# Conditional gated MLP, then shared plus two routed experts per sample

A Trainium2 kernel in raw Bass, and a series of changes to it. Each change is traced through the code, then its result is given.

For each sample the kernel computes a layer-0 gated MLP with the top expert, adds the residual, and then a shared expert plus two weighted routed experts. Weights and activations are split into high parts by the scalar engine and low parts by the vector engine, and the tensor engine forms each product in three passes. The SP queue loads raw blocks into single or paired buffers and reloads them when `s_tr` or `s_w_lo` says the data has been consumed. Layer-0 operands pass through seven transposed batches per sample, six of them through the two `turned` buffers. Each engine but GpSimd, which only does setup, runs its own prologue, a loop over samples and a last sample, and the engines are ordered against each other only by counting semaphores.

## The inputs

The reference program's inputs, by name, type and shape:

~~~text
x: float32 [16, 256, 256]
cond_8: float32 [16, 8]
L0_cond_W_up: float32 [8, 512, 256]
L0_cond_b_up: float32 [8, 512]
L0_cond_W_gate: float32 [8, 512, 256]
L0_cond_b_gate: float32 [8, 512]
L0_cond_W_down: float32 [8, 256, 512]
L0_cond_b_down: float32 [8, 256]
L1_cond_skill_gate: float32 [8, 256, 1024]
L1_cond_skill_up: float32 [8, 256, 1024]
L1_cond_skill_down: float32 [8, 1024, 256]
L1_cond_shared_gate: float32 [256, 1024]
L1_cond_shared_up: float32 [256, 1024]
L1_cond_shared_down: float32 [1024, 256]
~~~

## The kernel

This version passes the check below.

~~~python
from contextlib import ExitStack
import concourse.bass as bass
from concourse import mybir
P = 128
ALU = mybir.AluOpType
ACT = mybir.ActivationFunctionType
F32 = mybir.dt.float32
F32R = mybir.dt.float32r
I32 = mybir.dt.int32
U32 = mybir.dt.uint32
NUM_MOE_LAYERS = 12
MIX = 1.0 / NUM_MOE_LAYERS
PLAN = [("S", 0), ("S", 1), ("A", 0), ("A", 1), ("S", 2), ("A", 2), ("A", 3),
        ("L", 0), ("L", 1), ("B", 0), ("B", 1), ("S", 3), ("B", 2), ("B", 3)]
LAST_PLAN = [step for step in PLAN if step[0] != "L"]
NPOS = len(PLAN)
LAG = 2
GATE, UP, DOWN = range(3)
PIECES = 12
SPLIT_AT = {0: [2], 1: [3], 2: [4], 3: [5], 5: [6], 6: [7], 7: [8], 8: [9], 9: [10], 10: [11], 11: [12]}
LAST_SPLIT_AT = {0: [2], 1: [3], 2: [4], 3: [5], 4: [6], 5: [7], 6: [8], 7: [9], 8: [10], 9: [11]}
AHEAD = 1
SHARED_PIECES = 6
BLK = 32
X_BATCH, UP_BATCH, GATE_BATCH, DOWN_BATCH = 0, 1, 3, 5
BATCHES = 7
BATCH_AT = {0: 0, 1: 1, 2: 2, 3: 3, 4: 4, 6: 5, 7: 6}
def kernel_body(
    nc: bass.Bass,
    x: bass.AP,
    cond: bass.AP,
    up0_w: bass.AP,
    up0_b: bass.AP,
    gate0_w: bass.AP,
    gate0_b: bass.AP,
    down0_w: bass.AP,
    down0_b: bass.AP,
    skill_gate: bass.AP,
    skill_up: bass.AP,
    skill_down: bass.AP,
    shared_gate: bass.AP,
    shared_up: bass.AP,
    shared_down: bass.AP,
    out: bass.AP,
):
    B, S, D = x.shape
    E, H = up0_b.shape
    I = shared_gate.shape[1]
    SC, DC, HC = S // P, D // P, H // P
    HALF = I // 2
    IC = HALF // P
    assert (SC, DC, HC, IC) == (2, 2, 4, 4) and cond.shape == (B, E) and E == 8
    Q = P // BLK
    DQ, HQ = D // Q, H // Q
    def position(b, j):
        return 2 + NPOS * b + j
    def piece(b, m):
        return SHARED_PIECES + PIECES * b + m
    def batch(s, i):
        return BATCHES * s + i
    ctx = ExitStack()
    with ctx:
        def sb(name, shape, dt=F32):
            return ctx.enter_context(nc.sbuf_tensor(name, shape, dt))
        def bank(name, shape):
            return ctx.enter_context(nc.psum_tensor(name, shape, F32))
        def sem(name):
            return ctx.enter_context(nc.semaphore(name))
        ident = sb("ident", [P, P])
        ones = sb("ones", [B, P])
        logits = sb("logits", [B, E])
        top = sb("top", [B, 8])
        top_at = sb("top_at", [B, 8], U32)
        neg_max = sb("neg_max", [B, 1])
        exps = sb("exps", [B, 8])
        exp_sum = sb("exp_sum", [B, 1])
        exp_inv = sb("exp_inv", [B, 1])
        probs = sb("probs", [B, 2])
        pair_sum = sb("pair_sum", [B, 1])
        pair_inv = sb("pair_inv", [B, 1])
        pair_w = sb("pair_w", [B, 2])
        pair_w2 = sb("pair_w2", [B, 2])
        choice = sb("choice", [B, 2])
        choice_diag = sb("choice_diag", [B, B, 2])
        weight = sb("weight", [B, 2])
        weight_diag = sb("weight_diag", [B, B, 2])
        route = sb("route", [P, B, 2])
        expert = sb("expert", [P, B, 2], I32)
        bias_rows = sb("bias_rows", [E * HC, 2, P])
        bias_down_rows = sb("bias_down_rows", [E, D])
        bias_up = sb("bias_up", [P, E * HC])
        bias_gate = sb("bias_gate", [P, E * HC])
        bias_down = sb("bias_down", [P, E * DC])
        x_raw = sb("x_raw", [P, S // BLK, DQ])
        up0_raw = sb("up0_raw", [P, H // BLK, DQ])
        gate0_raw = sb("gate0_raw", [P, H // BLK, DQ])
        down0_raw = sb("down0_raw", [P, D // BLK, HQ])
        turned = [sb(f"turned{r}", [P, H]) for r in range(2)]
        xT = sb("xT", [P, DC, S])
        xT_hi, xT_lo = sb("xT_hi", [P, DC, S], F32R), sb("xT_lo", [P, DC, S], F32R)
        up0_hi, up0_lo = sb("up0_hi", [P, DC, H], F32R), sb("up0_lo", [P, DC, H], F32R)
        gate0_hi, gate0_lo = sb("gate0_hi", [P, DC, H], F32R), sb("gate0_lo", [P, DC, H], F32R)
        down0_hi, down0_lo = sb("down0_hi", [P, HC, D], F32R), sb("down0_lo", [P, HC, D], F32R)
        x1T = sb("x1T", [P, DC, S])
        x1_hi, x1_lo = sb("x1_hi", [P, DC, S], F32R), sb("x1_lo", [P, DC, S], F32R)
        raw = [[sb(f"raw{r}_{k}", [P, DC * HALF]) for k in ("gate", "up", "down")] for r in range(2)]
        w_hi = [[sb(f"w_hi{r}_{k}", [P, DC * HALF], F32R) for k in ("gate", "up", "down")] for r in range(4)]
        w_lo = [[sb(f"w_lo{r}_{k}", [P, DC * HALF], F32R) for k in ("gate", "up", "down")] for r in range(4)]
        act_out = sb("act_out", [P, 2, 2, S])
        hidden = sb("hidden", [P, 2, 2, S])
        h_hi = [sb(f"h_hi{r}", [P, 2, S], F32R) for r in range(2)]
        h_lo = [sb(f"h_lo{r}", [P, 2, S], F32R) for r in range(2)]
        y = sb("y", [P, SC, D])
        gate_ps = [bank(f"gate_ps{r}", [P, 2, S]) for r in range(2)]
        up_ps = [bank(f"up_ps{r}", [P, 2, S]) for r in range(2)]
        sum0_ps = [bank(f"sum0_ps{r}", [P, 512]) for r in range(2)]
        out_ps = [bank(f"out_ps{r}", [P, 512]) for r in range(2)]
        s_ident0 = sem("ident_zeroed")
        s_ident = sem("ident_ready")
        s_cond = sem("cond_loaded")
        s_bias = sem("bias_loaded")
        s_chain = sem("vector_chain")
        s_top = sem("top_ready")
        s_exp = sem("exps_ready")
        s_diag = sem("choice_diag_ready")
        s_spread = sem("choices_spread")
        s_wdiag = sem("weight_diag_ready")
        s_wspread = sem("weights_spread")
        s_expert = sem("experts_ready")
        s_biasT = sem("bias_transposed")
        s_x = sem("x_loaded")
        s_w0 = [sem(f"layer0_{k}_loaded") for k in ("gate", "up", "down")]
        s_raw = [[sem(f"raw{r}_{k}_loaded") for k in ("gate", "up", "down")] for r in range(2)]
        s_tr = sem("batch_transposed")
        s_tr_hi = sem("batch_hi_ready")
        s_tr_lo = sem("batch_lo_ready")
        s_w_hi = sem("piece_hi_ready")
        s_w_lo = sem("piece_lo_ready")
        s_gu = sem("gate_up_done")
        s_act = sem("act_done")
        s_mul = sem("hidden_done")
        s_h_hi = sem("hidden_hi_ready")
        s_h_lo = sem("hidden_lo_ready")
        s_down = sem("down_done")
        s_act_c0 = sem("last_act_chunk0_done")
        s_mul_c0 = sem("last_hidden_chunk0_done")
        s_h_hi_c0 = sem("last_hidden_chunk0_hi_ready")
        s_h_lo_c0 = sem("last_hidden_chunk0_lo_ready")
        s_x1T = sem("x1T_ready")
        s_x1_hi = sem("x1_hi_ready")
        s_x1_lo = sem("x1_lo_ready")
        s_free = [sem(f"out_bank{r}_read") for r in range(2)]
        s_out = sem("out_stored")
        def half_of(kind, k):
            return k // 2 + (2 if kind == "S" else 0)
        def chunk(r, kind, dc, ic):
            c = dc * HALF + ic * P
            return w_hi[r][kind][:, c:c + P], w_lo[r][kind][:, c:c + P]
        def raw_order(t, kind):
            return t[:, :].rearrange("p (k a c) -> p k c a", c=DC, a=P) if kind == DOWN else t[:, :]
        def split_view(t, kind):
            return t[:, :].rearrange("p (k c a) -> p k c a", c=DC, a=P) if kind == DOWN else t[:, :]
        def sum_cols(sc):
            return out_ps[sc][:, 0:D].rearrange("p (c a) -> p c a", c=DC)
        def y_cols(sc):
            return y[:, sc, :].rearrange("p (a c) -> p c a", c=DC)
        def batch_views(i):
            flat = "p a b -> p (a b)"
            if i == X_BATCH:
                return tuple(t[:, :, :].rearrange(flat) for t in (xT, xT_hi, xT_lo))
            t = turned[i % 2]
            if i < GATE_BATCH:
                return t[:, :], up0_hi[:, i - UP_BATCH, :], up0_lo[:, i - UP_BATCH, :]
            if i < DOWN_BATCH:
                return t[:, :], gate0_hi[:, i - GATE_BATCH, :], gate0_lo[:, i - GATE_BATCH, :]
            k = 2 * (i - DOWN_BATCH)
            return (t[:, :].rearrange("p (k a c) -> p k c a", c=DC, a=P),
                    down0_hi[:, k:k + 2, :].rearrange("p k (c a) -> p k c a", c=DC),
                    down0_lo[:, k:k + 2, :].rearrange("p k (c a) -> p k c a", c=DC))
        def loop(eng, count):
            return nc.Fori(0, count, engines=(eng.engine,), hint_back_edge=True)
        block = ctx.enter_context(nc.Block())
        @block.sync
        def _(sp):
            out_rows = out.rearrange("b (c p) d -> b p c d", c=SC)
            x_blocks = x.rearrange("b (n r) (q k) -> b q r n k", r=BLK, q=Q)
            layer0_blocks = [gate0_w.rearrange("e (n r) (q k) -> e q r n k", r=BLK, q=Q),
                             up0_w.rearrange("e (n r) (q k) -> e q r n k", r=BLK, q=Q),
                             down0_w.rearrange("e (n r) (q k) -> e q r n k", r=BLK, q=Q)]
            layer0_raw = [gate0_raw, up0_raw, down0_raw]
            skill_rows = [skill_gate.rearrange("e (p c) i -> e p c i", p=P),
                          skill_up.rearrange("e (p c) i -> e p c i", p=P),
                          skill_down.rearrange("e (c p) d -> e p c d", p=P)]
            shared_rows = [shared_gate.rearrange("(p c) i -> p c i", p=P),
                           shared_up.rearrange("(p c) i -> p c i", p=P),
                           shared_down.rearrange("(c p) d -> p c d", p=P)]
            def raw_view(r, kind):
                return raw[r][kind][:, :].rearrange("p (c n) -> p c n", c=(IC if kind == DOWN else DC))
            def load_blocks(raw, blocks, at, loaded):
                for q in range(Q):
                    sp.dma_start(raw[q * BLK:(q + 1) * BLK, :, :],
                                 blocks[bass.ds(at, 1), q].rearrange("o r n k -> (o r) n k")).then_inc(loaded, 16)
            def load_x(s):
                load_blocks(x_raw, x_blocks, s, s_x)
            def load_layer0(kind, e):
                load_blocks(layer0_raw[kind], layer0_blocks[kind], e, s_w0[kind])
            def load_piece(m, e):
                h, kind = m // 3, m % 3
                k = h % 2
                rows = skill_rows[kind][bass.ds(e, 1)].rearrange("o p c n -> (o p) c n")
                part = rows[:, k * IC:(k + 1) * IC, :] if kind == DOWN else rows[:, :, k * HALF:(k + 1) * HALF]
                sp.dma_start(raw_view(h % 2, kind), part).then_inc(s_raw[h % 2][kind], 16)
            def pick(s, choice_no):
                return sp.value_load(expert[0:1, bass.ds(s, 1), choice_no:choice_no + 1].rearrange("p a b -> p (a b)"),
                                     min_val=0, max_val=E - 1)
            sp.dma_start(logits[:, :], cond[:, :]).then_inc(s_cond, 16)
            load_x(0)
            for k, bias in enumerate((up0_b, gate0_b)):
                for q in range(Q):
                    sp.dma_start(bias_rows[:, k, q * BLK:(q + 1) * BLK],
                                 bias.rearrange("e (q c r) -> q e c r", q=Q, c=HC)[q]).then_inc(s_bias, 16)
            sp.dma_start(bias_down_rows[:, :], down0_b[:, :]).then_inc(s_bias, 16)
            sp.dma_start(raw_view(0, GATE), shared_rows[GATE][:, :, 0:HALF]).then_inc(s_raw[0][GATE], 16)
            sp.wait_ge(s_expert, 1)
            e_a = pick(0, 0)
            for kind in (UP, GATE, DOWN):
                load_layer0(kind, e_a)
            sp.dma_start(raw_view(0, UP), shared_rows[UP][:, :, 0:HALF]).then_inc(s_raw[0][UP], 16)
            sp.dma_start(raw_view(0, DOWN), shared_rows[DOWN][:, 0:IC, :]).then_inc(s_raw[0][DOWN], 16)
            for kind in (GATE, UP):
                sp.dma_start(raw_view(1, kind), shared_rows[kind][:, :, HALF:I]).then_inc(s_raw[1][kind], 16)
            sp.dma_start(raw_view(1, DOWN), shared_rows[DOWN][:, IC:2 * IC, :]).then_inc(s_raw[1][DOWN], 16)
            e_next = pick(1, 0)
            sp.wait_ge(s_tr, batch(0, X_BATCH) + 1)
            load_x(1)
            sp.wait_ge(s_w_lo, 1)
            load_piece(0, e_a)
            for kind, last in ((UP, UP_BATCH + 1), (GATE, GATE_BATCH + 1)):
                sp.wait_ge(s_tr, batch(0, last) + 1)
                load_layer0(kind, e_next)
            for m in (1, 2):
                sp.wait_ge(s_w_lo, m + 1)
                load_piece(m, e_a)
            sp.wait_ge(s_tr, batch(0, DOWN_BATCH + 1) + 1)
            load_layer0(DOWN, e_next)
            for m in range(3, 6):
                sp.wait_ge(s_w_lo, m + 1)
                load_piece(m, e_a)
            e_b = pick(0, 1)
            for m in (6, 7):
                sp.wait_ge(s_w_lo, piece(0, m - 6) + 1)
                load_piece(m, e_b)
            def store(b):
                sp.wait_ge(s_free[0], b + 2)
                sp.wait_ge(s_free[1], b + 2)
                sp.dma_start(out_rows[bass.ds(b, 1)].rearrange("o p c d -> (o p) c d"), y[:, :, :]).then_inc(s_out, 16)
            def rest_of_b(b):
                e = pick(b, 1)
                for m in range(8, PIECES):
                    sp.wait_ge(s_w_lo, piece(b, m - 6) + 1)
                    load_piece(m, e)
            def sample(b, layer0):
                rest_of_b(b)
                if layer0:
                    e0 = pick(b + 2, 0)
                    sp.wait_ge(s_tr, batch(b + 1, X_BATCH) + 1)
                    load_x(b + 2)
                    sp.wait_ge(s_tr, batch(b + 1, UP_BATCH + 1) + 1)
                    load_layer0(UP, e0)
                    sp.wait_ge(s_tr, batch(b + 1, GATE_BATCH + 1) + 1)
                    load_layer0(GATE, e0)
                    sp.wait_ge(s_tr, batch(b + 1, DOWN_BATCH + 1) + 1)
                    load_layer0(DOWN, e0)
                e_first = pick(b + 1, 0)
                for m in range(6):
                    sp.wait_ge(s_w_lo, piece(b, m + 6) + 1)
                    load_piece(m, e_first)
                e_second = pick(b + 1, 1)
                sp.wait_ge(s_w_lo, piece(b + 1, 0) + 1)
                load_piece(6, e_second)
                store(b)
                sp.wait_ge(s_w_lo, piece(b + 1, AHEAD) + 1)
                load_piece(7, e_second)
            with loop(sp, B - 2) as b:
                sample(b, True)
            sample(B - 2, False)
            rest_of_b(B - 1)
            store(B - 1)
            sp.wait_ge(s_out, 16 * (B + 1))
        @block.gpsimd
        def _(pool):
            pool.sem_inc(s_out, 16)
            nc.gpsimd.memset(ident[:, :], 0.0).then_inc(s_ident0, 1)
            nc.gpsimd.memset(ones[:, :], 1.0).then_inc(s_ident, 1)
            pool.wait_ge(s_ident0, 1)
            nc.gpsimd.affine_select(out=ident[:, :], in_=ident[:, :], compare_op=ALU.not_equal, fill=1.0,
                                    base=0, pattern=[[-1, P]], channel_multiplier=1).then_inc(s_ident, 1)
        @block.scalar
        def _(act):
            def split_hi(b, m, place, nth):
                h, kind = m // 3 % 4, m % 3
                act.wait_ge(s_raw[h % 2][kind], 16 * nth)
                nc.scalar.activation(split_view(w_hi[place][kind], kind), raw_order(raw[h % 2][kind], kind),
                                     ACT.Copy).then_inc(s_w_hi, 1)
            def split_hi_shared(m):
                split_hi(0, m, 2 + m // 3, 1)
            def split_hi_routed(b, m):
                if m >= PIECES:
                    b, m = b + 1, m - PIECES
                split_hi(b, m, m // 3 % 2, 2 * b + m // 6 + 2)
            def transposed_hi(s, i):
                act.wait_ge(s_tr, batch(s, i) + 1)
                turned_cols, hi, _ = batch_views(i)
                nc.scalar.activation(hi, turned_cols, ACT.Copy).then_inc(s_tr_hi, 1)
            def activate(n, r, kind, k, e):
                act.wait_ge(s_gu, n + 1)
                if kind == "L":
                    for c in range(2):
                        ins = nc.scalar.activation(act_out[:, r, c, :], up_ps[r][:, c, :], ACT.Silu,
                                                   bias=bias_up[:, bass.ds(e * HC + 2 * k + c, 1)])
                    ins.then_inc(s_act, 1)
                else:
                    nc.scalar.activation(act_out[:, r, :, :].rearrange("p a b -> p (a b)"),
                                         gate_ps[r][:, :, :].rearrange("p a b -> p (a b)"),
                                         ACT.Gelu_apprx_tanh).then_inc(s_act, 1)
            def hidden_hi(n, r, used=True):
                act.wait_ge(s_mul, n + 1)
                if used:
                    act.wait_ge(s_down, n - 1)
                nc.scalar.activation(h_hi[r][:, :, :].rearrange("p a b -> p (a b)"),
                                     hidden[:, r, :, :].rearrange("p a b -> p (a b)"), ACT.Copy).then_inc(s_h_hi, 1)
            def last_activate(n, r):
                act.wait_ge(s_gu, n + 1)
                for c, done in enumerate((s_act_c0, s_act)):
                    nc.scalar.activation(act_out[:, r, c, :], gate_ps[r][:, c, :],
                                         ACT.Gelu_apprx_tanh).then_inc(done, 1)
            def last_hidden_hi(n, r, b):
                act.wait_ge(s_down, n - 1)
                act.wait_ge(s_mul_c0, b + 1)
                nc.scalar.activation(h_hi[r][:, 0, :], hidden[:, r, 0, :], ACT.Copy).then_inc(s_h_hi_c0, 1)
                act.wait_ge(s_mul, n + 1)
                nc.scalar.activation(h_hi[r][:, 1, :], hidden[:, r, 1, :], ACT.Copy).then_inc(s_h_hi, 1)
            def next_x1_hi(s):
                act.wait_ge(s_x1T, s + 1)
                nc.scalar.activation(x1_hi[:, :, :].rearrange("p a b -> p (a b)"),
                                     x1T[:, :, :].rearrange("p a b -> p (a b)"), ACT.Copy).then_inc(s_x1_hi, 1)
            def evacuate(b, n_last):
                act.wait_ge(s_down, n_last + 1)
                act.wait_ge(s_out, 16 * (b + 1))
                nc.scalar.activation(y_cols(0), sum_cols(0), ACT.Copy).then_inc(s_free[0], 1)
            def pick(s):
                return act.value_load(expert[0:1, bass.ds(s, 1), 0:1].rearrange("p a b -> p (a b)"),
                                      min_val=0, max_val=E - 1)
            act.wait_ge(s_top, 1)
            nc.scalar.activation(exps[:, :], top[:, :], ACT.Exp, bias=neg_max[:, 0:1],
                                 accum_out=exp_sum[:, 0:1]).then_inc(s_exp, 1)
            transposed_hi(0, X_BATCH)
            split_hi_shared(0)
            act.wait_ge(s_expert, 1)
            e0 = pick(0)
            for i in range(1, BATCHES):
                transposed_hi(0, i)
            nc.scalar.preload_act_table(ACT.Silu)
            split_hi_shared(1)
            split_hi_shared(2)
            act.wait_ge(s_free[1], 1)
            activate(0, 0, "L", 0, e0)
            hidden_hi(0, 0, used=False)
            activate(1, 1, "L", 1, e0)
            hidden_hi(1, 1, used=False)
            for m in range(3, 5):
                split_hi_shared(m)
            next_x1_hi(0)
            split_hi_shared(5)
            split_hi_routed(0, 0)
            nc.scalar.preload_act_table(ACT.Gelu_apprx_tanh)
            with loop(act, B - 1) as b:
                e0 = pick(b + 1)
                split_hi_routed(b, AHEAD)
                for j, (kind, k) in enumerate(PLAN[:-1]):
                    n = position(b, j)
                    activate(n, j % 2, kind, k, e0)
                    hidden_hi(n, j % 2)
                    if j in BATCH_AT:
                        transposed_hi(b + 1, BATCH_AT[j])
                    for m in SPLIT_AT.get(j, ()):
                        split_hi_routed(b, m)
                n, r = position(b, NPOS - 1), (NPOS - 1) % 2
                last_activate(n, r)
                next_x1_hi(b + 1)
                last_hidden_hi(n, r, b)
                evacuate(b, n)
            b = B - 1
            split_hi_routed(b, AHEAD)
            for j, (kind, k) in enumerate(LAST_PLAN[:-1]):
                n = position(b, j)
                activate(n, j % 2, kind, k, None)
                hidden_hi(n, j % 2)
                for m in LAST_SPLIT_AT.get(j, ()):
                    split_hi_routed(b, m)
            n, r = position(b, len(LAST_PLAN) - 1), (len(LAST_PLAN) - 1) % 2
            last_activate(n, r)
            last_hidden_hi(n, r, b)
            evacuate(b, n)
        @block.vector
        def _(dve):
            def split_lo(m, place, number):
                h, kind = m // 3 % 4, m % 3
                dve.wait_ge(s_w_hi, number + 1)
                nc.vector.tensor_tensor(split_view(w_lo[place][kind], kind), raw_order(raw[h % 2][kind], kind),
                                        split_view(w_hi[place][kind], kind).bitcast(F32),
                                        ALU.subtract).then_inc(s_w_lo, 1)
            def split_lo_shared(m):
                split_lo(m, 2 + m // 3, m)
            def split_lo_routed(b, m):
                if m >= PIECES:
                    b, m = b + 1, m - PIECES
                split_lo(m, m // 3 % 2, piece(b, m))
            def transpose_batch(s, i):
                if i == X_BATCH:
                    dve.wait_ge(s_x, 16 * Q * (s + 1))
                    dst = xT[:, :, :].rearrange("p c (n r) -> p c n r", r=BLK)
                    src = x_raw[:, :, :].rearrange("p n (a c) -> p c n a", c=DC)
                elif i < DOWN_BATCH:
                    kind, dc = (UP, i - UP_BATCH) if i < GATE_BATCH else (GATE, i - GATE_BATCH)
                    dve.wait_ge(s_w0[kind], 16 * Q * (s + 1))
                    raw0 = up0_raw if kind == UP else gate0_raw
                    dst = turned[i % 2][:, :].rearrange("p (c q r) -> p q c r", c=HC, q=Q)
                    src = raw0[:, :, :].rearrange("p (q c) (a k) -> p k q c a", q=Q, k=DC)[:, dc]
                else:
                    dve.wait_ge(s_w0[DOWN], 16 * Q * (s + 1))
                    k = 2 * (i - DOWN_BATCH)
                    dst = turned[i % 2][:, :].rearrange("p (c n r) -> p c n r", c=2, r=BLK)
                    src = down0_raw[:, :, k * BLK:(k + 2) * BLK].rearrange("p n (c a) -> p c n a", c=2)
                nc.vector.transpose(dst, src).then_inc(s_tr, 1)
            def transposed_lo(s, i):
                dve.wait_ge(s_tr_hi, batch(s, i) + 1)
                turned_cols, hi, lo = batch_views(i)
                nc.vector.tensor_tensor(lo, turned_cols, hi.bitcast(F32), ALU.subtract).then_inc(s_tr_lo, 1)
            def multiply(n, r, kind, k, b, e):
                dve.wait_ge(s_act, n + 1)
                flat = "p a b -> p (a b)"
                if kind == "L":
                    for c in range(2):
                        ins = nc.vector.scalar_tensor_tensor(
                            out=hidden[:, r, c, :], in0=gate_ps[r][:, c, :],
                            scalar=bias_gate[:, bass.ds(e * HC + 2 * k + c, 1)], in1=act_out[:, r, c, :],
                            op0=ALU.add, op1=ALU.mult)
                    ins.then_inc(s_mul, 1)
                elif kind == "S":
                    nc.vector.tensor_tensor(hidden[:, r, :, :].rearrange(flat), up_ps[r][:, :, :].rearrange(flat),
                                            act_out[:, r, :, :].rearrange(flat), ALU.mult).then_inc(s_mul, 1)
                else:
                    nc.vector.scalar_tensor_tensor(
                        out=hidden[:, r, :, :].rearrange(flat), in0=act_out[:, r, :, :].rearrange(flat),
                        scalar=route[:, bass.ds(b, 1), "AB".index(kind):"AB".index(kind) + 1].rearrange(flat),
                        in1=up_ps[r][:, :, :].rearrange(flat), op0=ALU.mult, op1=ALU.mult).then_inc(s_mul, 1)
            def hidden_lo(n, r):
                dve.wait_ge(s_h_hi, n + 1)
                flat = "p a b -> p (a b)"
                nc.vector.tensor_tensor(h_lo[r][:, :, :].rearrange(flat), hidden[:, r, :, :].rearrange(flat),
                                        h_hi[r][:, :, :].rearrange(flat).bitcast(F32), ALU.subtract).then_inc(s_h_lo, 1)
            def last_multiply(n, r, b):
                for c, (ready, value, done) in enumerate(((s_act_c0, b + 1, s_mul_c0), (s_act, n + 1, s_mul))):
                    dve.wait_ge(ready, value)
                    nc.vector.scalar_tensor_tensor(
                        out=hidden[:, r, c, :], in0=act_out[:, r, c, :],
                        scalar=route[:, bass.ds(b, 1), 1:2].rearrange("p a b -> p (a b)"),
                        in1=up_ps[r][:, c, :], op0=ALU.mult, op1=ALU.mult).then_inc(done, 1)
            def last_hidden_lo(n, r, b):
                for c, (ready, value, done) in enumerate(((s_h_hi_c0, b + 1, s_h_lo_c0), (s_h_hi, n + 1, s_h_lo))):
                    dve.wait_ge(ready, value)
                    nc.vector.tensor_tensor(h_lo[r][:, c, :], hidden[:, r, c, :], h_hi[r][:, c, :].bitcast(F32),
                                            ALU.subtract).then_inc(done, 1)
            def next_x1T(s, n, e):
                dve.wait_ge(s_down, n + 1)
                for dc in range(DC):
                    ins = nc.vector.scalar_tensor_tensor(
                        out=x1T[:, dc, :], in0=sum0_ps[dc][:, 0:S],
                        scalar=bias_down[:, bass.ds(e + dc * E, 1)],
                        in1=xT[:, dc, :], op0=ALU.add, op1=ALU.add)
                ins.then_inc(s_x1T, 1)
            def next_x1_lo(s):
                dve.wait_ge(s_x1_hi, s + 1)
                flat = "p a b -> p (a b)"
                nc.vector.tensor_tensor(x1_lo[:, :, :].rearrange(flat), x1T[:, :, :].rearrange(flat),
                                        x1_hi[:, :, :].rearrange(flat).bitcast(F32), ALU.subtract).then_inc(s_x1_lo, 1)
            def evacuate(b, n_last):
                dve.wait_ge(s_down, n_last + 1)
                dve.wait_ge(s_out, 16 * (b + 1))
                nc.vector.tensor_copy(y_cols(1), sum_cols(1)).then_inc(s_free[1], 1)
            def pick(s):
                return dve.value_load(expert[0:1, bass.ds(s, 1), 0:1].rearrange("p a b -> p (a b)"),
                                      min_val=0, max_val=E - 1)
            links = [0]
            def chained(ins):
                links[0] += 1
                ins.then_inc(s_chain, 1)
                dve.wait_ge(s_chain, links[0])
            dve.wait_ge(s_cond, 16)
            chained(nc.vector.max(top[:, :], logits[:, :]))
            nc.vector.tensor_scalar(neg_max[:, :], top[:, 0:1], -1.0, None, ALU.mult).then_inc(s_top, 1)
            chained(nc.vector.max_index(top_at[:, :], top[:, :], logits[:, :]))
            chained(nc.vector.tensor_copy(choice[:, :], top_at[:, 0:2]))
            def diagonal(dst, src):
                return nc.vector.tensor_tensor(dst[:, :, :],
                                               src[:, :].rearrange("p (o c) -> p o c", o=1).to_broadcast([B, B, 2]),
                                               ident[0:B, 0:B].rearrange("p (b o) -> p b o", o=1).to_broadcast([B, B, 2]),
                                               ALU.mult)
            dve.wait_ge(s_ident, 2)
            diagonal(choice_diag, choice).then_inc(s_diag, 1)
            dve.wait_ge(s_exp, 1)
            chained(nc.vector.reciprocal(exp_inv[:, :], exp_sum[:, :]))
            dve.wait_ge(s_spread, 1)
            nc.vector.tensor_copy(expert[:, :, :].rearrange("p b c -> p (b c)"), sum0_ps[1][:, 0:2 * B]).then_inc(s_expert, 1)
            chained(nc.vector.tensor_scalar(probs[:, :], exps[:, 0:2], exp_inv[:, 0:1], None, ALU.mult))
            chained(nc.vector.tensor_tensor(pair_sum[:, :], probs[:, 0:1], probs[:, 1:2], ALU.add))
            chained(nc.vector.reciprocal(pair_inv[:, :], pair_sum[:, :]))
            chained(nc.vector.tensor_scalar(pair_w[:, :], probs[:, :], pair_inv[:, 0:1], None, ALU.mult))
            chained(nc.vector.tensor_scalar(pair_w2[:, :], pair_w[:, :], 1.0 - MIX, None, ALU.mult))
            chained(nc.vector.scalar_tensor_tensor(out=weight[:, :], in0=pair_w[:, :], scalar=MIX, in1=pair_w2[:, :],
                                                   op0=ALU.mult, op1=ALU.add))
            diagonal(weight_diag, weight).then_inc(s_wdiag, 1)
            dve.wait_ge(s_wspread, 1)
            nc.vector.tensor_copy(route[:, :, :].rearrange("p b c -> p (b c)"), out_ps[0][:, 0:2 * B]).then_inc(s_free[0], 1)
            dve.wait_ge(s_biasT, 1)
            nc.vector.tensor_copy(bias_up[:, :], out_ps[1][:, 0:E * HC])
            nc.vector.tensor_copy(bias_gate[:, :], out_ps[1][:, P:P + E * HC])
            nc.vector.tensor_copy(bias_down[:, :], out_ps[1][:, 2 * P:2 * P + E * DC]).then_inc(s_free[1], 1)
            dve.wait_ge(s_free[0], 1)
            dve.wait_ge(s_free[1], 1)
            e0 = pick(0)
            transpose_batch(0, X_BATCH)
            transposed_lo(0, X_BATCH)
            split_lo_shared(0)
            for i in range(1, BATCHES):
                transpose_batch(0, i)
                transposed_lo(0, i)
            split_lo_shared(1)
            split_lo_shared(2)
            for k in range(2):
                multiply(k, k, "L", k, None, e0)
                hidden_lo(k, k)
            split_lo_shared(3)
            next_x1T(0, 1, e0)
            next_x1_lo(0)
            split_lo_shared(4)
            split_lo_shared(5)
            split_lo_routed(0, 0)
            x1_at = PLAN.index(("L", 1)) + LAG + 1
            with loop(dve, B - 1) as b:
                e0 = pick(b + 1)
                split_lo_routed(b, AHEAD)
                for j, (kind, k) in enumerate(PLAN[:-1]):
                    n = position(b, j)
                    if j == x1_at:
                        next_x1T(b + 1, position(b, j - LAG - 1), e0)
                    multiply(n, j % 2, kind, k, b, e0)
                    if j in BATCH_AT:
                        transpose_batch(b + 1, BATCH_AT[j])
                    for m in SPLIT_AT.get(j - 1, ()):
                        split_lo_routed(b, m)
                    hidden_lo(n, j % 2)
                    if j in BATCH_AT:
                        transposed_lo(b + 1, BATCH_AT[j])
                n, r = position(b, NPOS - 1), (NPOS - 1) % 2
                last_multiply(n, r, b)
                last_hidden_lo(n, r, b)
                next_x1_lo(b + 1)
                evacuate(b, n)
            b = B - 1
            split_lo_routed(b, AHEAD)
            for j, (kind, k) in enumerate(LAST_PLAN[:-1]):
                n = position(b, j)
                multiply(n, j % 2, kind, k, b, None)
                for m in LAST_SPLIT_AT.get(j - 1, ()):
                    split_lo_routed(b, m)
                hidden_lo(n, j % 2)
            n, r = position(b, len(LAST_PLAN) - 1), (len(LAST_PLAN) - 1) % 2
            last_multiply(n, r, b)
            last_hidden_lo(n, r, b)
            evacuate(b, n)
        @block.tensor
        def _(pe):
            def three_passes(ps, w, m, first, last):
                nc.tensor.matmul(ps, w[0], m[0], start=first, stop=False)
                nc.tensor.matmul(ps, w[0], m[1], start=False, stop=False)
                return nc.tensor.matmul(ps, w[1], m[0], start=False, stop=last)
            def gate_up(n, r, kind, k, fresh=False):
                if not fresh:
                    pe.wait_ge(s_mul, n - 1)
                for c in range(2):
                    for ps, what in ((gate_ps, GATE), (up_ps, UP)):
                        for dc in range(DC):
                            if kind == "L":
                                col = slice((2 * k + c) * P, (2 * k + c + 1) * P)
                                hi, lo = (gate0_hi, gate0_lo) if what == GATE else (up0_hi, up0_lo)
                                w = hi[:, dc, col], lo[:, dc, col]
                                m = xT_hi[:, dc, :], xT_lo[:, dc, :]
                            else:
                                w = chunk(half_of(kind, k), what, dc, 2 * (k % 2) + c)
                                m = x1_hi[:, dc, :], x1_lo[:, dc, :]
                            ins = three_passes(ps[r][:, c, :], w, m, dc == 0, dc == DC - 1)
                ins.then_inc(s_gu, 1)
            def down(n, r, kind, k, first, last, b=None):
                if not last:
                    pe.wait_ge(s_h_lo, n + 1)
                if kind == "L":
                    for c in range(2):
                        hc = 2 * k + c
                        for dc in range(DC):
                            col = slice(dc * P, (dc + 1) * P)
                            ins = three_passes(sum0_ps[dc][:, 0:S],
                                               (down0_hi[:, hc, col], down0_lo[:, hc, col]),
                                               (h_hi[r][:, c, :], h_lo[r][:, c, :]),
                                               hc == 0, hc == HC - 1)
                else:
                    if first:
                        for sc in range(SC):
                            for dc in range(DC):
                                nc.tensor.matmul(out_ps[sc][:, dc * P:(dc + 1) * P], x1T[:, dc, sc * P:(sc + 1) * P],
                                                 ident[:, :], is_transpose=True, start=(dc == 0), stop=False,
                                                 skip_group_check=True)
                    place = half_of(kind, k)
                    for c in range(2):
                        if last:
                            pe.wait_ge(*((s_h_lo_c0, b + 1) if c == 0 else (s_h_lo, n + 1)))
                        at = (2 * (k % 2) + c) * D
                        w = w_hi[place][DOWN][:, at:at + D], w_lo[place][DOWN][:, at:at + D]
                        for sc in range(SC):
                            col = slice(sc * P, (sc + 1) * P)
                            h = h_hi[r][:, c, col], h_lo[r][:, c, col]
                            ps = out_ps[sc][:, 0:D]
                            for a, (i1, i2) in enumerate(((0, 0), (0, 1), (1, 0))):
                                ins = nc.tensor.matmul(ps, h[i1], w[i2], start=False,
                                                       stop=(last and c == 1 and a == 2), skip_group_check=True)
                ins.then_inc(s_down, 1)
            pe.wait_ge(s_ident, 2)
            pe.wait_ge(s_diag, 1)
            nc.tensor.matmul(sum0_ps[1][:, 0:2 * B], ones[:, :], choice_diag[:, :, :].rearrange("p a b -> p (a b)"),
                             start=True, stop=True).then_inc(s_spread, 1)
            pe.wait_ge(s_wdiag, 1)
            nc.tensor.matmul(out_ps[0][:, 0:2 * B], ones[:, :], weight_diag[:, :, :].rearrange("p a b -> p (a b)"),
                             start=True, stop=True).then_inc(s_wspread, 1)
            pe.wait_ge(s_bias, 16 * (2 * Q + 1))
            for c in range(2):
                nc.tensor.transpose(out_ps[1][:, c * P:c * P + E * HC], bias_rows[:, c, :], ident[0:E * HC, 0:E * HC])
            for dc in range(DC):
                at = 2 * P + dc * E
                ins = nc.tensor.transpose(out_ps[1][:, at:at + E],
                                          bias_down_rows[:, :].rearrange("e (p c) -> e c p", c=DC)[:, dc, :],
                                          ident[0:E, 0:E])
            ins.then_inc(s_biasT, 1)
            pe.wait_ge(s_tr_lo, batch(0, GATE_BATCH + 1) + 1)
            for k in range(2):
                gate_up(k, k, "L", k, fresh=True)
            pe.wait_ge(s_tr_lo, batch(0, DOWN_BATCH + 1) + 1)
            pe.wait_ge(s_expert, 1)
            for k in range(2):
                down(k, k, "L", k, False, False)
            pe.wait_ge(s_w_lo, 2)
            def sample(b, plan, layer0):
                steps = len(plan)
                pe.wait_ge(s_x1_lo, b + 1)
                for j in range(steps + LAG):
                    if j < steps:
                        kind, k = plan[j]
                        if kind in "AB" and k % 2 == 0:
                            pe.wait_ge(s_w_lo, piece(b, 6 * (kind == "B") + 3 * (k // 2) + UP) + 1)
                        if kind == "L" and k == 0:
                            pe.wait_ge(s_tr_lo, batch(b + 1, GATE_BATCH + 1) + 1)
                        gate_up(position(b, j), j % 2, kind, k)
                    if j >= LAG:
                        kind, k = plan[j - LAG]
                        if kind in "AB" and k % 2 == 0:
                            pe.wait_ge(s_w_lo, piece(b, 6 * (kind == "B") + 3 * (k // 2) + DOWN) + 1)
                        if kind == "L" and k == 0:
                            pe.wait_ge(s_tr_lo, batch(b + 1, DOWN_BATCH + 1) + 1)
                            pe.wait_ge(s_x1T, b + 1)
                        if j == LAG:
                            pe.wait_ge(s_free[0], b + 1)
                            pe.wait_ge(s_free[1], b + 1)
                        down(position(b, j - LAG), j % 2, kind, k, j == LAG, j == steps + LAG - 1, b)
            with loop(pe, B - 1) as b:
                sample(b, PLAN, True)
            sample(B - 1, LAST_PLAN, False)
_INS = ['x', 'cond_8', 'L0_cond_W_up', 'L0_cond_b_up', 'L0_cond_W_gate', 'L0_cond_b_gate', 'L0_cond_W_down',
        'L0_cond_b_down', 'L1_cond_skill_gate', 'L1_cond_skill_up', 'L1_cond_skill_down', 'L1_cond_shared_gate',
        'L1_cond_shared_up', 'L1_cond_shared_down']
def kernel(**inputs):
    import numpy as _np
    import concourse.bacc as _bacc
    from concourse import mybir as _mybir
    from concourse.bass_utils import run_bass_kernel_spmd as _run
    nc = _bacc.Bacc("TRN2", target_bir_lowering=False, num_devices=1)
    arrays, args = {}, []
    for name in _INS:
        a = _np.ascontiguousarray(inputs[name])
        arrays[f"in_{name}_dram"] = a
        args.append(nc.dram_tensor(f"in_{name}_dram", a.shape, _mybir.dt.from_np(a.dtype), kind="ExternalInput").ap())
    shape = arrays["in_x_dram"].shape
    args.append(nc.dram_tensor("out_dram", shape, _mybir.dt.float32, kind="ExternalOutput").ap())
    kernel_body(nc, *args)
    r = _run(nc, [arrays], core_ids=[0])
    return r.results[0]["out_dram"]
~~~

## The check

Each version is built for the chip and then run in the instruction-level simulator with its race detector on. The run must end, and the outputs must be finite and agree with the reference within bounds. A version can fail by a data race (a PSUM bank conflict among them), a semaphore race, a deadlock, NaN or inf, wrong values, a read of memory that it has not written, or a refusal by the build. The simulator fills memory that was never written with NaN and refuses most reads of bytes that still belong to an earlier tile.

## Change 1, to the kernel above

~~~diff
--- before.py
+++ after.py
@@ -523,6 +523,16 @@
             diagonal(weight_diag, weight).then_inc(s_wdiag, 1)
             dve.wait_ge(s_wspread, 1)
             nc.vector.tensor_copy(route[:, :, :].rearrange("p b c -> p (b c)"), out_ps[0][:, 0:2 * B]).then_inc(s_free[0], 1)
+            dve.wait_ge(s_expert, 1)
+            e0 = pick(0)
+            transpose_batch(0, X_BATCH)
+            transposed_lo(0, X_BATCH)
+            split_lo_shared(0)
+            transpose_batch(0, 1)
+            for i in range(1, BATCHES):
+                if i + 1 < BATCHES:
+                    transpose_batch(0, i + 1)
+                transposed_lo(0, i)
             dve.wait_ge(s_biasT, 1)
             nc.vector.tensor_copy(bias_up[:, :], out_ps[1][:, 0:E * HC])
             nc.vector.tensor_copy(bias_gate[:, :], out_ps[1][:, P:P + E * HC])
~~~

The vector engine now runs a pipelined sequence of sample 0's layer-0 transposes, their low parts and `split_lo_shared(0)` before the bias copies, ahead of the existing sequence. Two things are to be checked: whether each `turned` buffer is fully read before `transpose_batch` rewrites it, and whether the counts of `s_tr`, `s_tr_lo` and `s_w_lo` still match the batch and piece numbers their waiters use.

`t = turned[i % 2]` gives batches 1 and 3 the same buffer, `turned[1]`. In the added lines the vector queue holds transpose 1, transpose 2, `transposed_lo(0, 1)`, transpose 3. The third reads `turned[1]` and the fourth writes it, waiting only for `s_w0[GATE]` at 64, a DMA count. The last wait that reports vector progress is inside `transposed_lo(0, 1)`: `s_tr_hi` at 2. The scalar engine raises it after `s_tr` reaches 2, so it proves transpose 1 done and nothing later. The Trainium skill's VectorE page calls the drain between ops a start-to-start gap, not a data fence. The read and the rewrite of `turned[1]` are therefore unordered.

The untouched lines below run all seven batches and piece 0 again. They take `s_tr` and `s_tr_lo` to 14 for sample 0, and `s_w_lo` to 2 from piece 0 alone, where waiters take 2 to mean piece 1. That second fault stands later in the vector queue, so the overwrite of `turned[1]` is met first.

Verdict: it fails with a data race.

Result: the version failed with a data race.

~~~text
RaceCondition: Single-core race (core 0)
WRITE(turned1) without proper synchronization with prior op READ(turned1) which is DVE instruction #21, but this WRITE is only synchronized with DVE instructions through #19.
Prior Instruction I-1024 : DVE TensorTensor wait:S[batch_hi_ready]>=2 out=[dt.float32r@up0_lo_set:[[1024, 128], [1, 512]]] in=[dt.float32@turned1_set:[[512, 128], [1, 512]], dt.float32@up0_hi_set:[[1024, 128], [1, 512]]] op=AluOpType.subtract  update:S[batch_lo_ready]++1
Current Instruction I-1026 : DVE StreamTranspose wait:S[layer0_gate_loaded]>=64 out=[dt.float32@turned1_set:[[512, 128], [32, 4], [128, 4], [1, 32]]] in=[dt.float32@gate0_raw_set:[[1024, 128], [2, 512]]]  update:S[batch_transposed]++1
~~~

## Change 2, to the kernel above

~~~diff
--- before.py
+++ after.py
@@ -215,16 +215,16 @@
                                      min_val=0, max_val=E - 1)
             sp.dma_start(logits[:, :], cond[:, :]).then_inc(s_cond, 16)
             load_x(0)
+            sp.dma_start(raw_view(0, GATE), shared_rows[GATE][:, :, 0:HALF]).then_inc(s_raw[0][GATE], 16)
+            sp.wait_ge(s_expert, 1)
+            e_a = pick(0, 0)
+            for kind in (UP, GATE, DOWN):
+                load_layer0(kind, e_a)
             for k, bias in enumerate((up0_b, gate0_b)):
                 for q in range(Q):
                     sp.dma_start(bias_rows[:, k, q * BLK:(q + 1) * BLK],
                                  bias.rearrange("e (q c r) -> q e c r", q=Q, c=HC)[q]).then_inc(s_bias, 16)
             sp.dma_start(bias_down_rows[:, :], down0_b[:, :]).then_inc(s_bias, 16)
-            sp.dma_start(raw_view(0, GATE), shared_rows[GATE][:, :, 0:HALF]).then_inc(s_raw[0][GATE], 16)
-            sp.wait_ge(s_expert, 1)
-            e_a = pick(0, 0)
-            for kind in (UP, GATE, DOWN):
-                load_layer0(kind, e_a)
             sp.dma_start(raw_view(0, UP), shared_rows[UP][:, :, 0:HALF]).then_inc(s_raw[0][UP], 16)
             sp.dma_start(raw_view(0, DOWN), shared_rows[DOWN][:, 0:IC, :]).then_inc(s_raw[0][DOWN], 16)
             for kind in (GATE, UP):
@@ -362,16 +362,15 @@
                 transposed_hi(0, i)
             nc.scalar.preload_act_table(ACT.Silu)
             split_hi_shared(1)
-            split_hi_shared(2)
             act.wait_ge(s_free[1], 1)
-            activate(0, 0, "L", 0, e0)
-            hidden_hi(0, 0, used=False)
-            activate(1, 1, "L", 1, e0)
-            hidden_hi(1, 1, used=False)
-            for m in range(3, 5):
+            for k in range(2):
+                activate(k, k, "L", k, e0)
+                hidden_hi(k, k, used=False)
+            for m in (2, 3):
                 split_hi_shared(m)
             next_x1_hi(0)
-            split_hi_shared(5)
+            for m in (4, 5):
+                split_hi_shared(m)
             split_hi_routed(0, 0)
             nc.scalar.preload_act_table(ACT.Gelu_apprx_tanh)
             with loop(act, B - 1) as b:
@@ -417,6 +416,8 @@
                     b, m = b + 1, m - PIECES
                 split_lo(m, m // 3 % 2, piece(b, m))
             def transpose_batch(s, i):
+                if i >= 3:
+                    dve.wait_ge(s_tr_lo, batch(s, i - 2) + 1)
                 if i == X_BATCH:
                     dve.wait_ge(s_x, 16 * Q * (s + 1))
                     dst = xT[:, :, :].rearrange("p c (n r) -> p c n r", r=BLK)
@@ -523,29 +524,32 @@
             diagonal(weight_diag, weight).then_inc(s_wdiag, 1)
             dve.wait_ge(s_wspread, 1)
             nc.vector.tensor_copy(route[:, :, :].rearrange("p b c -> p (b c)"), out_ps[0][:, 0:2 * B]).then_inc(s_free[0], 1)
+            dve.wait_ge(s_expert, 1)
+            e0 = pick(0)
+            transpose_batch(0, X_BATCH)
+            transposed_lo(0, X_BATCH)
+            split_lo_shared(0)
+            transpose_batch(0, 1)
+            for i in range(1, BATCHES):
+                if i + 1 < BATCHES:
+                    transpose_batch(0, i + 1)
+                transposed_lo(0, i)
             dve.wait_ge(s_biasT, 1)
             nc.vector.tensor_copy(bias_up[:, :], out_ps[1][:, 0:E * HC])
             nc.vector.tensor_copy(bias_gate[:, :], out_ps[1][:, P:P + E * HC])
             nc.vector.tensor_copy(bias_down[:, :], out_ps[1][:, 2 * P:2 * P + E * DC]).then_inc(s_free[1], 1)
-            dve.wait_ge(s_free[0], 1)
+            split_lo_shared(1)
             dve.wait_ge(s_free[1], 1)
-            e0 = pick(0)
-            transpose_batch(0, X_BATCH)
-            transposed_lo(0, X_BATCH)
-            split_lo_shared(0)
-            for i in range(1, BATCHES):
-                transpose_batch(0, i)
-                transposed_lo(0, i)
-            split_lo_shared(1)
-            split_lo_shared(2)
             for k in range(2):
                 multiply(k, k, "L", k, None, e0)
                 hidden_lo(k, k)
-            split_lo_shared(3)
+            for m in (2, 3):
+                split_lo_shared(m)
             next_x1T(0, 1, e0)
             next_x1_lo(0)
-            split_lo_shared(4)
-            split_lo_shared(5)
+            for m in (4, 5):
+                split_lo_shared(m)
+            dve.wait_ge(s_free[0], 1)
             split_lo_routed(0, 0)
             x1_at = PLAN.index(("L", 1)) + LAG + 1
             with loop(dve, B - 1) as b:
~~~

Bias loads move behind the layer-0 loads, the vector engine pipelines sample 0's transposes before the bias copies under a new `s_tr_lo` wait, and some shared splits move later. Two things are to be checked: whether the `s_tr_lo` wait in `transpose_batch` protects `turned` and can always be met, and whether the reordered queues wait on `s_expert`, `s_biasT`, `s_free` and `s_w_hi` without a cycle.

Batches `i` and `i - 2` share `turned[i % 2]`. Its readers are the scalar copy and `transposed_lo`, which itself waits on `s_tr_hi` for that copy, so its `s_tr_lo` increment marks the last read. Batches 3 to 6 of sample 0 ask for 2 to 5. The vector queue runs transposes 1 and 2, low part 1, transpose 3, low part 2, transpose 4, so the low part asked for always stands earlier. The loop issues each batch's low part before the next transpose.

`s_expert` rests on `s_cond`, `s_ident`, `s_exp` and `s_spread`, none of which needs a bias load. SP then issues nine bias loads, the 144 of `pe.wait_ge(s_bias, 16 * (2 * Q + 1))`, and `s_biasT` needs no transposed batch. The scalar engine issues pieces 0 and 1 before its `s_free[1]` wait. Pieces 2 and 3 follow position 1 on both engines, the x1 step comes next, so `pe.wait_ge(s_x1_lo, b + 1)` still covers them, then 4 and 5. `s_w_hi` thus rises in the order asked, the route copy raised `s_free[0]`, and no circle forms.

Verdict: it passes the check.

Result: the version passed the check.

## Change 3, to the kernel above

~~~diff
--- before.py
+++ after.py
@@ -541,11 +541,13 @@
             for k in range(2):
                 multiply(k, k, "L", k, None, e0)
                 hidden_lo(k, k)
-            split_lo_shared(3)
+            for m in (2, 3):
+                split_lo_shared(m)
             next_x1T(0, 1, e0)
             next_x1_lo(0)
-            split_lo_shared(4)
-            split_lo_shared(5)
+            for m in (4, 5):
+                split_lo_shared(m)
+            dve.wait_ge(s_free[0], 1)
             split_lo_routed(0, 0)
             x1_at = PLAN.index(("L", 1)) + LAG + 1
             with loop(dve, B - 1) as b:
~~~

After the two "L" positions the vector prologue now calls `split_lo_shared` for pieces 2 and 3, loops over 4 and 5, and waits on `s_free[0]` before `split_lo_routed(0, 0)`. Two things are to be checked: whether every value of `s_w_lo` still stands for the piece its waiters expect, and whether `raw[0][DOWN]` holds shared piece 2 whenever `split_lo_shared(2)` reads it.

`s_w_lo` rises once per `split_lo` call, whatever the piece. Above the changed lines the prologue has already run pieces 0, 1 and 2, which makes 3. The new loop runs piece 2 again, making 4, and only then piece 3, making 5. SP takes 4 to mean piece 3 and reloads `raw[1][GATE]` on it, possibly before `split_lo_shared(3)` has read that buffer.

Shared piece 2 is loaded into `raw[0][DOWN]` once, bringing `s_raw[0][DOWN]` to 16. The first `split_lo_shared(2)` brings `s_w_lo` to 3. In `for m in (1, 2):` SP waits for exactly that and issues `load_piece(2, e_a)`, whose target is `raw[0][DOWN]` and which takes its count to 32. The second `split_lo_shared(2)` waits only for `s_w_hi` at 3, a scalar copy made when the count was 16. No line orders this read against the reload, so it can subtract the shared high part from routed or half-written bytes. It precedes `split_lo_shared(3)` in the vector queue, so this race is met before the miscount does harm.

Verdict: it fails with a data race.

Result: the version failed with a data race.

~~~text
RaceCondition: Single-core race (core 0)
READ(raw0_down) without proper synchronization with prior op WRITE(raw0_down) that updates raw0_down_loaded to 32, but this READ only waited on raw0_down_loaded >= 16. The prior op is SDMA packets on HWDGE queue of SP (qSPDynamicHW) engines 0,1,2,3,4,5,6,7,8,9,10,11,12,13,14,15 (#46 on engine 0).
Prior Instruction I-167 :  SP DMACopy wait:S[piece_lo_ready]>=3 out=[dt.float32@raw0_down_set:[[1024, 128], [256, 4], [1, 256]], R64[SP_bcreg0_lo:SP_bcreg0_hi]] in=[dt.float32@in_L1_cond_skill_down_dram_set:R[SP_tmp_135][[256, 128], [32768, 4], [1, 256]], R64[SP_bcreg0_lo:SP_bcreg0_hi]] queue=qSPDynamicHW mode=Copy oob_is_err=True cce_op=AluOpType.bypass single_packet=False ant_dge_precooked=True  update:S[raw0_down_loaded]+=16
[cut]
~~~

## Change 4, on top of change 2

~~~diff
--- before.py
+++ after.py
@@ -538,8 +538,17 @@
             nc.vector.tensor_copy(bias_up[:, :], out_ps[1][:, 0:E * HC])
             nc.vector.tensor_copy(bias_gate[:, :], out_ps[1][:, P:P + E * HC])
             nc.vector.tensor_copy(bias_down[:, :], out_ps[1][:, 2 * P:2 * P + E * DC]).then_inc(s_free[1], 1)
+            dve.wait_ge(s_free[0], 1)
+            dve.wait_ge(s_free[1], 1)
+            e0 = pick(0)
+            transpose_batch(0, X_BATCH)
+            transposed_lo(0, X_BATCH)
+            split_lo_shared(0)
+            for i in range(1, BATCHES):
+                transpose_batch(0, i)
+                transposed_lo(0, i)
             split_lo_shared(1)
-            dve.wait_ge(s_free[1], 1)
+            split_lo_shared(2)
             for k in range(2):
                 multiply(k, k, "L", k, None, e0)
                 hidden_lo(k, k)
~~~

After the bias copies the vector engine gains waits on `s_free`, a serial sequence of sample 0's transposes and low parts, and calls to `split_lo_shared(0)` and `split_lo_shared(2)`. Two things are to be checked: whether `s_tr`, `s_tr_lo` and `s_w_lo` advance once per batch or piece, as their waiters assume, and whether `x_raw`, the layer-0 raw buffers and `raw` still hold the data read.

The version it starts from runs batches 0 to 6 and piece 0 before the bias copies, which leaves `s_tr` and `s_tr_lo` at 7 and `s_w_lo` at 1. The added lines run them again, to 14 and 2. SP takes `s_tr` at 8, `batch(b + 1, X_BATCH) + 1` for `b` = 0, as sample 1's first batch, so the counts no longer name what was done.

The first `transpose_batch(0, X_BATCH)` raises `s_tr` to 1. SP waits for that in `sp.wait_ge(s_tr, batch(0, X_BATCH) + 1)`, then `load_x(1)` writes `x_raw` with four DMAs that take `s_x` from 64 to 128. The added transpose waits for `16 * Q * (s + 1)`, 64, already met by sample 0. Nothing orders its read of `x_raw` against those four writes.

Lower down, `split_lo_shared(2)` asks for `s_w_hi` at 3 before any `multiply`, while the scalar engine makes piece 2 only after `hidden_hi` has seen `s_mul` at 2. That circle lies behind the `x_raw` read in the vector queue, so the race is met first.

Verdict: it fails with a data race.

Result: the version failed with a data race.

~~~text
RaceCondition: Single-core race (core 0)
READ(x_raw) without proper synchronization with prior op WRITE(x_raw) that updates x_loaded to 80, but this READ only waited on x_loaded >= 64. The prior op is SDMA packets on HWDGE queue of SP (qSPDynamicHW) engines 0,1,2,3,4,5,6,7,8,9,10,11,12,13,14,15 (#32 on engine 0).
Prior Instruction I-128 :  SP DMACopy wait:S[batch_transposed]>=1 out=[dt.float32@x_raw_set:[[512, 32], [64, 8], [1, 64]]] in=[dt.float32@in_x_dram_set+65536:[[256, 32], [8192, 8], [1, 64]]] queue=qSPDynamicHW mode=Copy oob_is_err=True cce_op=AluOpType.bypass single_packet=False ant_dge_precooked=True  update:S[x_loaded]+=16
Current Instruction I-1063 : DVE StreamTranspose wait:S[x_loaded]>=64 out=[dt.float32@xT_set:[[512, 128], [1, 512]]] in=[dt.float32@x_raw_set:[[512, 128], [1, 2], [2, 256]]]  update:S[batch_transposed]++1
~~~
